# Gated attention with rotary scores, then a top-two routed expert feed-forward

A Trainium2 kernel in raw Bass, and a series of changes to it. Each change is traced through the code, then its result is given.

The kernel runs five engine programs that are ordered by counting semaphores. Over eight batches, `pipeline` overlaps three stages: normalisation and projection, then attention with squared-ReLU scores, the gate and a second normalisation, then the router and a scatter of token rows into per-expert regions of `slots`. Vector computes tables that map 72 blocks of 128 rows to experts, and the sync engine loads each block into one of four slots of `xb`. Tensor, ACT and Vector carry a block through both expert matmuls, and Pool scatters the scaled result from `yb` to `y2`. At the end the two expert rows of each token are loaded into `fin` and added into `acc`, which is stored as the output.

## The inputs

The reference program's inputs, by name, type and shape:

~~~text
L0_attn_x: float32 [8, 512, 128]
L0_attn_g: float32 [1]
L0_attn_uv_w: float32 [640, 128]
L0_attn_gamma: float32 [2, 128]
L0_attn_beta: float32 [2, 128]
L0_attn_w_rel: float32 [255]
L0_attn_o_w: float32 [128, 256]
L0_attn_res_scale: float32 [128]
L0_ffn_gamma: float32 [128]
L0_ffn_beta: float32 [128]
L0_ffn_Wr: float32 [128, 8]
L0_ffn_br: float32 [8]
L0_ffn_W1: float32 [8, 128, 512]
L0_ffn_b1: float32 [8, 512]
L0_ffn_W2: float32 [8, 512, 128]
L0_ffn_b2: float32 [8, 128]
~~~

## The kernel

This version passes the check below. Parts that the changes do not touch are left out, as marked.

~~~python
import concourse.bass as bass
from concourse import mybir
from contextlib import ExitStack
BATCH, L, D, S, E = 8, 512, 128, 128, 256
NE, F, TOPK = 8, 512, 2
P = 128
T = L // P
NT = BATCH * T
ROWS = BATCH * L
REGION = ROWS + P
SLOTS = NE * REGION + P
NBLK = -(-(ROWS * TOPK // P + NE - 1) // 4) * 4
RW = D + 2
NOWHERE = ROWS * TOPK + 808
EPS = 1e-5
POOL0, ROPE, SOFT, TOP, POS = 17, 4, 8, 3, 8
TAIL_AT, TAB, C_ROW = 2, 16, 5
HALF = S // 2
def build_layer(nc, x, g, uv_w, gamma, beta, w_rel, o_w, res_scale, ffn_gamma, ffn_beta,
                Wr, br, W1, b1, W2, b2, rope_cos, rope_sin, out):
    f32, u32, i32 = mybir.dt.float32, mybir.dt.uint32, mybir.dt.int32
    ALU = mybir.AluOpType
    ACT = mybir.ActivationFunctionType
    AX = mybir.AxisListType.X
    slots = nc.dram_tensor("slots", [SLOTS, RW], f32).ap()
    y2 = nc.dram_tensor("y2", [ROWS * TOPK, D], f32).ap()
    w_long = nc.dram_tensor("w_long", [1, 2 * L - 1], f32).ap()
    NREL = w_rel.shape[1]
    ctx = ExitStack()
    with ctx:
        def sb(name, shape, dt=f32):
            return ctx.enter_context(nc.sbuf_tensor(name, shape, dt))
        def sem(name):
            return ctx.enter_context(nc.semaphore(name))
        def ps(name, shape):
            return ctx.enter_context(nc.psum_tensor(name, shape, f32))
        B_xT, B_m = ps("B_xT", [P, 512]), ps("B_m", [P, 512])
        B_uv, B_S, B_o = ps("B_uv", [P, 1024]), ps("B_S", [P, 2, 512]), ps("B_o", [P, 1024])
        B_T = (B_xT[:, 0:P], B_m[:, 0:P])
# ... lines 40 to 59 left out
        G = sb("G", [P, 7 * P])
# ... lines 61 to 64 left out
        RA = sb("RA", [P, 2, L])
        RB = sb("RB", [P, 2, L])
        RC = sb("RC", [P, 2, L])
# ... lines 68 to 109 left out
        K = sb("K", [P, T, L])
# ... lines 111 to 145 left out
        tail_pos = sb("tail_pos", [P, NE], u32)
        ge = sb("ge", [P, NBLK, NE])
        gen = sb("gen", [P, NBLK, NE])
        blk_e = sb("blk_e", [P, NBLK])
        blk_s = sb("blk_s", [P, NBLK])
        blk_r = sb("blk_r", [P, NBLK])
        blk_r2 = sb("blk_r2", [P, NBLK])
        row_tab = sb("row_tab", [P, NBLK], i32)
        w_tab = sb("w_tab", [P, NBLK], i32)
        d_tab = sb("d_tab", [P, NBLK], i32)
        xb = sb("xb", [P, 4, RW])
        xbT = sb("xbT", [P, 2, P])
        h, hT = K[:, 0:2, :], K[:, 2:4, :]
        yd = sb("yd", [P, 2, D])
        yb = sb("yb", [P, 4, D])
        fin = W1s[:, :].rearrange("p (n t k d) -> p n t k d", n=4, t=T, k=TOPK)
        s_dve0 = sem("setup_dve_step")
        s_ld_uvw, s_ld_small, s_ld_skew = sem("uvw_loaded"), sem("small_loaded"), sem("skew_loaded")
        s_w_row, s_ld_rope, s_ld_rep, s_ld_w = sem("bias_row_filled"), sem("rope_loaded"), sem("rep_loaded"), sem("experts_loaded")
        s_pool0 = sem("pool_constants")
        s_wT_ps, s_wT = sem("weights_transposed_psum"), sem("weights_transposed")
        s_rt = sem("rope_tables_step")
        s_c_ps, s_c = sem("c_psum"), sem("c_step")
        x_loaded = sem("x_loaded")
# ... lines 170 to 174 left out
        s_ps, s_evac, k_ready = sem("scores_ps"), sem("scores_biased"), sem("k_ready")
        av_ps, gated, ow_ps, x1_ready = sem("av_ps"), sem("gated"), sem("ow_ps"), sem("x1_ready")
        ln2_step, ln2_var, ln2_rstd = sem("ln2_step"), sem("ln2_var"), sem("ln2_rstd")
        ln2_done = sem("ln2_done")
        xn_step, acc_ready = sem("xn_step"), sem("acc_ready")
        xnT_ps, xnT_ready, logit_ps = sem("xnT_ps"), sem("xnT_ready"), sem("logit_ps")
        soft_step, exp_done = sem("softmax_step"), sem("exp_done")
        top_step, prefix_ps, pos_step = sem("top_step"), sem("prefix_ps"), sem("pos_step")
        scattered = sem("scattered")
        cnt_ps, tab_step, tails = sem("count_ps"), sem("table_step"), sem("tails_zeroed")
        blk_loaded = [sem(f"blk_loaded{n}") for n in range(4)]
        blk_stored = [sem(f"blk_stored{n}") for n in range(4)]
        xbT_ps, xbT_ready = sem("xbT_ps"), sem("xbT_ready")
        h_ps, h_ready = sem("h_ps"), sem("h_ready")
        hT_ps, hT_ready = sem("hT_ps"), sem("hT_ready")
        y_ps, yd_ready, y_ready = sem("y_ps"), sem("yd_ready"), sem("y_ready")
        fin_loaded = [sem(f"fin_loaded{n}") for n in range(4)]
        fin_step = sem("fin_step")
        stored = sem("stored")
        takes_wait = {e.engine: sem(f"takes_wait_{n}") for n, e in
                      enumerate((nc.vector, nc.gpsimd, nc.sync))}
        block = ctx.enter_context(nc.Block())
        def after(eng, s, value):
            if not isinstance(value, int) or value > 0:
                eng.wait_ge(s, value)
        def tok(b):
            return bass.ds(b * T, T)
        def apart(eng):
            eng.sem_inc(takes_wait[eng.engine], 1)
        def pipeline(eng):
            yield 0, None, None
            yield 1, 0, None
            yield 2, 1, 0
            with eng.Fori(2, BATCH - 1) as i:
                yield i + 1, i, i - 1
            yield None, BATCH - 1, BATCH - 2
            yield None, None, BATCH - 1
        def over_blocks(eng, first):
            for n in range(first, 4):
                yield n, n
            with eng.Fori(4, NBLK - 4, 4) as i:
                for k in range(4):
                    yield i + k, 4 + k
            for n in range(NBLK - 4, NBLK + 2):
                yield n, n
        def slot_count(n, m):
            return 16 * (m // 4 + 1) + 4 * (n - m)
        @block.sync
        def _(sp):
            sp.dma_start(uvw_raw[:, :, :], uv_w.rearrange("(c p) d -> p c d", p=P)).then_inc(s_ld_uvw, 16)
            def load_x(b):
                sp.dma_start(x_all[:, b * T:(b + 1) * T, :],
                             x[b, :, :].rearrange("(t p) d -> p t d", p=P)).then_inc(x_loaded, 16)
                sp.wait_ge(x_loaded, 16 * (b + 1))
            load_x(0)
            sp.dma_start(cosT[:, :], rope_cos).then_inc(s_ld_rope, 16)
            sp.dma_start(sinT[:, :], rope_sin).then_inc(s_ld_rope, 16)
            load_x(1)
            sp.dma_start(W1s[:, :].rearrange("p (e f) -> p e f", e=NE),
                         W1.rearrange("e h f -> h e f")).then_inc(s_ld_w, 16)
            sp.dma_start(W2s[:, :].rearrange("p (e c d) -> p e c d", e=NE, c=T),
                         W2.rearrange("e (c p) d -> p e c d", p=P)).then_inc(s_ld_w, 16)
            for b in range(2, BATCH):
                load_x(b)
            sp.dma_start(b1_rows[:, :], b1.rearrange("e (c p) -> (e c) p", p=P)).then_inc(s_ld_w, 16)
            sp.dma_start(b2_row[:, :], b2.rearrange("e d -> (e d)").unsqueeze(0)).then_inc(s_ld_w, 16)
            sp.wait_ge(res_step, 2 * BATCH)
            sp.wait_ge(xs_ready, BATCH)
            sp.dma_start(b1_rep, b1.rearrange("e f -> (e f)").partition_broadcast(P)).then_inc(s_ld_w, 16)
            sp.wait_ge(scattered, 16 * TOPK * T * BATCH)
            sp.wait_ge(tails, 16 * (NE + 1))
            sp.wait_ge(tab_step, TAB)
            def load_block(n, k):
                row = sp.value_load(row_tab[0:1, bass.ds(n, 1)], min_val=0, max_val=SLOTS - P)
                sp.dma_start(xb[:, k, :], slots[bass.ds(row, P), :]).then_inc(blk_loaded[k], 16)
            for n in range(4):
                load_block(n, n)
            with sp.Fori(1, NBLK // 4) as q:
                for k in range(4):
                    n = q * 4 + k
                    sp.wait_ge(y_ready, n - 3)
                    apart(sp)
                    sp.wait_ge(blk_stored[k], q * 16)
                    apart(sp)
                    load_block(n, k)
            for k in range(4):
                sp.wait_ge(blk_stored[k], 16 * (NBLK // 4))
            for b in range(BATCH):
                if b >= 4:
                    sp.wait_ge(fin_step, 2 * (b - 4) + 2)
                sp.dma_start(fin[:, b % 4].rearrange("p t k d -> p t (k d)"), y2[b * L * TOPK:(b + 1) * L * TOPK, :].rearrange(
                    "(t p k) d -> p t (k d)", p=P, k=TOPK)).then_inc(fin_loaded[b % 4], 16)
        @block.gpsimd
        def _(pool):
            pool.memset(ones[:, :], 1.0).then_inc(s_pool0, 1)
            pool.memset(ident[:, :], 0.0).then_inc(s_pool0, 1)
            pool.memset(flip[:, :], 0.0).then_inc(s_pool0, 1)
            pool.memset(minus_half[:, :], -0.5).then_inc(s_pool0, 1)
            pool.memset(upto[:, :, :], 1.0).then_inc(s_pool0, 1)
            pool.memset(zrow[:, :], 0.0).then_inc(s_pool0, 1)
            pool.iota(iota8[:, :], [[1, NE]], 0, 0, allow_small_or_imprecise_dtypes=True).then_inc(s_pool0, 1)
            pool.iota(region8[:, :], [[REGION, NE]], 0, 0, allow_small_or_imprecise_dtypes=True).then_inc(s_pool0, 1)
            pool.iota(tail8[:, :], [[REGION, NE]], 0, 1, allow_small_or_imprecise_dtypes=True).then_inc(s_pool0, 1)
            pool.iota(blk_id[:, :], [[1, NBLK]], 0, 0, allow_small_or_imprecise_dtypes=True).then_inc(s_pool0, 1)
            pool.iota(blk128[:, :], [[P, NBLK]], 0, 0, allow_small_or_imprecise_dtypes=True).then_inc(s_pool0, 1)
            pool.iota(dest[:, :, :], [[1, TOPK], [TOPK * P, T]], 0, TOPK,
                      allow_small_or_imprecise_dtypes=True).then_inc(s_pool0, 1)
            pool.wait_ge(s_pool0, 12)
            pool.affine_select(out=ident[:, :], in_=ident[:, :], compare_op=ALU.not_equal, fill=1.0,
                               base=0, pattern=[[-1, P]], channel_multiplier=1).then_inc(s_pool0, 1)
            pool.affine_select(out=flip[:, :], in_=flip[:, :], compare_op=ALU.not_equal, fill=1.0,
                               base=1 - P, pattern=[[1, P]], channel_multiplier=1).then_inc(s_pool0, 1)
            pool.affine_select(out=before[:, :], in_=ones[:, :], compare_op=ALU.is_gt, fill=0.0,
                               base=0, pattern=[[1, P]], channel_multiplier=-1).then_inc(s_pool0, 1)
            pool.affine_select(out=upto[:, :, :], in_=upto[:, :, :], compare_op=ALU.is_ge, fill=0.0,
                               base=0, pattern=[[1, NE], [-1, NE]], channel_multiplier=0).then_inc(s_pool0, 1)
            pool.memset(zrow[:, D:D + 1].bitcast(u32), NOWHERE).then_inc(s_pool0, 1)
            pool.wait_ge(s_pool0, POOL0)
            pool.dma_start(slots[NE * REGION:SLOTS, :], zrow[:, :]).then_inc(tails, 16)
            pool.wait_ge(s_ld_rep, 16 * 4)
            def ln1_pow(b):
                pool.wait_ge(ln1_var, b + 1)
                pool.tensor_tensor(rs1[:, :, :], pw1[:, :, :],
                                   minus_half[:, :].rearrange("p (a t) -> p a t", a=2),
                                   ALU.pow).then_inc(ln1_rstd, 1)
            def residual(b):
                pool.wait_ge(z_ready, b + 1)
                pool.tensor_tensor(z[:, :, :], z[:, :, :], res_rep[:, :].unsqueeze(1).broadcast_to([P, T, D]),
                                   ALU.mult).then_inc(res_step, 1)
                pool.wait_ge(res_step, 2 * b + 1)
                after(pool, x1_ready, b)
                pool.tensor_tensor(res[:, :, :], z[:, :, :], x_all[:, tok(b), :], ALU.add).then_inc(res_step, 1)
            def ln2_pow(b):
                pool.wait_ge(ln2_var, b + 1)
                pool.tensor_tensor(rs2[:, :, :], pw2[:, :, :],
                                   minus_half[:, :].rearrange("p (a t) -> p a t", a=2),
                                   ALU.pow).then_inc(ln2_rstd, 1)
            def rows_and_acc(b):
                pool.wait_ge(ln2_done, 2 * b + 1)
                pool.tensor_tensor(xg2[:, :, :], xs2[:, :, :], fg_rep[:, :].unsqueeze(1).broadcast_to([P, T, D]),
                                   ALU.mult).then_inc(xn_step, 1)
                pool.wait_ge(xn_step, 3 * b + 1)
                after(pool, scattered, 16 * TOPK * T * b)
                for k in range(TOPK):
                    pool.tensor_tensor(rows[:, k, :, 0:D], xg2[:, :, :],
                                       fb_rep[:, :].unsqueeze(1).broadcast_to([P, T, D]),
                                       ALU.add).then_inc(xn_step, 1)
                pool.wait_ge(ln2_done, 2 * b + 2)
                pool.tensor_tensor(acc[:, tok(b), :], x1[:, :, :], y[:, :, :], ALU.add).then_inc(acc_ready, 1)
            def scatter(b):
                pool.wait_ge(pos_step, POS * (b + 1))
                pool.wait_ge(xn_step, 3 * (b + 1))
                apart(pool)
                for k in range(TOPK):
                    for t in range(T):
                        c = k * T + t
                        pool.indirect_dma_start(
                            out=slots, out_offset=bass.IndirectOffsetOnAxis(ap=pos[:, c:c + 1], axis=0),
                            in_=rows[:, k, t, :], in_offset=None).then_inc(scattered, 16)
            for p, a, r in pipeline(pool):
                if p is not None:
                    ln1_pow(p)
# ... lines 337 to 343 left out
                if p is not None and a is not None:
                    residual(p)
            pool.wait_ge(tab_step, TAIL_AT)
            for e in range(NE):
                pool.indirect_dma_start(
                    out=slots, out_offset=bass.IndirectOffsetOnAxis(ap=tail_pos[:, e:e + 1], axis=0),
                    in_=zrow[:, :], in_offset=None).then_inc(tails, 16)
            def put(n, k):
                pool.wait_ge(y_ready, n + 1)
                apart(pool)
                pool.indirect_dma_start(
                    out=y2, out_offset=bass.IndirectOffsetOnAxis(ap=xb[:, k % 4, D:D + 1].bitcast(u32), axis=0),
                    in_=yb[:, k % 4, :], in_offset=None, bounds_check=ROWS * TOPK - 1,
                    oob_is_err=False).then_inc(blk_stored[k % 4], 16)
            with pool.Fori(0, NBLK // 4) as q:
                for k in range(4):
                    put(q * 4 + k, k)
        @block.scalar
        def _(act):
            act.dma_start(w_row[:, 0:NREL], w_rel).then_inc(s_ld_skew, 16)
            act.dma_start(ow_raw[:, :], o_w).then_inc(s_ld_uvw, 16)
            with nc.allow_non_contiguous_dma(reason="512 words, once"):
                for n, w in enumerate((gamma, beta)):
                    wt = w.rearrange("k s -> s k")
                    act.dma_start(gb[:, n, 0, :], wt).then_inc(s_ld_small, 16)
                    act.dma_start(gb[0:HALF, n, 1, :], wt[HALF:S, :]).then_inc(s_ld_small, 16)
                    act.dma_start(gb[HALF:S, n, 1, :], wt[0:HALF, :]).then_inc(s_ld_small, 16)
                act.dma_start(g_col[:, :], g.partition_broadcast(P)).then_inc(s_ld_small, 16)
                act.dma_start(wr_sb[:, :], Wr).then_inc(s_ld_small, 16)
            act.wait_ge(s_w_row, 1)
            act.dma_start(w_long, w_row[:, :]).then_inc(s_ld_skew, 16)
            act.wait_ge(s_ld_skew, 32)
            act.dma_start(w_skew[:, :], bass.AP(tensor=w_long.tensor, offset=0,
                                                ap=[[1, P], [1, 7 * P]])).then_inc(s_ld_skew, 16)
            act.dma_start(res_rep[:, :], res_scale.partition_broadcast(P)).then_inc(s_ld_rep, 16)
            act.dma_start(fg_rep[:, :], ffn_gamma.partition_broadcast(P)).then_inc(s_ld_rep, 16)
            act.dma_start(fb_rep[:, :], ffn_beta.partition_broadcast(P)).then_inc(s_ld_rep, 16)
            act.dma_start(br_rep[:, :], br.partition_broadcast(P)).then_inc(s_ld_rep, 16)
            def evac_xT(b):
                act.wait_ge(xT_ps, b + 1)
                after(act, proj_ps, 3 * b)
                nc.scalar.activation(xT[:, :], B_xT[:, :], ACT.Copy).then_inc(xT_ready, 1)
            def tanhs(b):
                for n, (th, ps) in enumerate(((th_u, B_uv), (th_b, B_xT), (th_v, B_uv))):
                    act.wait_ge(proj_ps, 3 * b + n + 1)
                    after(act, silu_done, 3 * b + n - 2)
                    nc.scalar.activation(th[:, :], ps[:, :], ACT.Tanh, scale=0.5).then_inc(tanh_done, 1)
            def evac_xnT(b):
                act.wait_ge(xnT_ps, b + 1)
                after(act, logit_ps, b)
                nc.scalar.activation(xnT[:, :], B_m[:, :], ACT.Copy).then_inc(xnT_ready, 1)
            def exps(b):
                act.wait_ge(soft_step, SOFT * b + 3)
                nc.scalar.activation(ex[:, :, :], lm[:, :, :], ACT.Exp).then_inc(exp_done, 1)
            for p, a, r in pipeline(act):
                if r is not None:
                    evac_xnT(r)
                if p is not None:
                    evac_xT(p)
                if r is not None:
                    exps(r)
                if p is not None:
                    tanhs(p)
            for n, m in over_blocks(act, -1):
                if m + 1 < NBLK:
                    act.wait_ge(xbT_ps, n + 2)
                    after(act, h_ps, n)
                    nc.scalar.activation(xbT[:, (m + 1) % 2, :], B_T[(m + 1) % 2], ACT.Copy).then_inc(xbT_ready, 1)
                if 0 <= m - 1 < NBLK:
                    act.wait_ge(hT_ps, n)
                    after(act, y_ps, n - 2)
                    nc.scalar.activation(hT[:, (m - 1) % 2, :], B_hT[(m - 1) % 2], ACT.Relu).then_inc(hT_ready, 1)
            for b in range(BATCH):
                act.wait_ge(fin_step, 2 * b + 2)
                act.dma_start(out[b, :, :].rearrange("(t p) d -> p t d", p=P), acc[:, b * T:(b + 1) * T, :]).then_inc(stored, 16)
            act.wait_ge(stored, 16 * BATCH)
        @block.tensor
        def _(te):
            te.wait_ge(s_pool0, POOL0)
            te.wait_ge(s_ld_uvw, 32)
            for c in range(4):
# ... lines 425 to 436 left out
            def transpose_x(b):
                te.wait_ge(xs_ready, b + 1)
                after(te, silu_done, 3 * b - 1)
                for t in range(T):
                    last = nc.tensor.transpose(B_xT[:, t * P:(t + 1) * P], xs[:, t, :], ident[:, :])
                last.then_inc(xT_ps, 1)
            def project(b):
# ... lines 444 to 448 left out
                last.then_inc(proj_ps, 1)
                nc.tensor.matmul(B_xT[:, :], uvT[:, 4 * P:5 * P], xT[:, :], start=True, stop=True).then_inc(proj_ps, 1)
                te.wait_ge(silu_done, 3 * b + 1)
                for t in range(T):
# ... lines 453 to 455 left out
            def scores(b):
                te.wait_ge(rope_step, ROPE * (b + 1))
                for j in range(T):
                    after(te, s_evac, 4 * b + j - 1)
                    nc.tensor.matmul(B_S[:, j % 2, :], qk[:, 1, j * P:(j + 1) * P], qk[:, 0, :],
                                     start=True, stop=True).then_inc(s_ps, 1)
            def attend(b):
                te.wait_ge(silu_done, 3 * b + 3)
                after(te, gated, b)
                for j in range(T):
                    te.wait_ge(k_ready, 4 * b + j + 1)
                    for c in range(2):
                        last = nc.tensor.matmul(B_o[:, c * 512:(c + 1) * 512], v2[:, j, c * P:(c + 1) * P],
                                                K[:, j, :], start=(j == 0), stop=(j == T - 1))
                last.then_inc(av_ps, 1)
            def output(b):
                te.wait_ge(gated, b + 1)
                after(te, pos_step, POS * (b - 1) + 1)
                for t in range(T):
                    for c in range(2):
                        last = nc.tensor.matmul(B_m[:, t * P:(t + 1) * P], go[:, c, t * P:(t + 1) * P], owT[:, c, :],
                                                start=(c == 0), stop=(c == 1))
                last.then_inc(ow_ps, 1)
            def transpose_xn(b):
                te.wait_ge(x1_ready, b + 1)
                te.wait_ge(xn_step, 3 * b + 2)
                for t in range(T):
                    last = nc.tensor.transpose(B_m[:, t * P:(t + 1) * P], rows[:, 0, t, 0:D], ident[:, :])
                last.then_inc(xnT_ps, 1)
            def router(b):
                te.wait_ge(xnT_ready, b + 1)
                for t in range(T):
                    last = nc.tensor.matmul(B_m[:, t * NE:(t + 1) * NE], xnT[:, t * P:(t + 1) * P], wr_sb[:, :],
                                            start=True, stop=True)
                last.then_inc(logit_ps, 1)
            def prefix(b):
                te.wait_ge(top_step, TOP * (b + 1))
                nc.tensor.matmul(B_m[:, 0:T * NE], before[:, :], sel[:, :, :], start=True, stop=False)
                for t in range(T - 1):
                    nc.tensor.matmul(B_m[:, (t + 1) * NE:T * NE], ones[:, :],
                                     sel[:, t, :].unsqueeze(1).broadcast_to([P, T - 1 - t, NE]),
                                     start=False, stop=False, skip_group_check=True)
                last = nc.tensor.matmul(B_m[:, 0:T * NE], ones[:, :], selcum[:, :].unsqueeze(1).broadcast_to([P, T, NE]),
                                        start=False, stop=True)
                last.then_inc(prefix_ps, 1)
            for p, a, r in pipeline(te):
                if a is not None:
                    scores(a)
                if r is not None:
                    transpose_xn(r)
                if p is not None:
                    transpose_x(p)
                if r is not None:
# ... lines 509 to 515 left out
                if a is not None:
                    output(a)
            te.wait_ge(pos_step, POS * BATCH)
            nc.tensor.matmul(B_m[:, 0:NE], ones[:, :], selcum[:, :], start=True, stop=True).then_inc(cnt_ps, 1)
            te.wait_ge(s_ld_w, 16 * 5)
            te.wait_ge(silu_done, 3 * BATCH)
            nc.tensor.transpose(B_xT[:, 0:NE * T], b1_rows[:, :], ident[0:NE * T, 0:NE * T]).then_inc(s_c_ps, 1)
            te.wait_ge(s_c, 1)
            for e in range(NE):
# ... lines 525 to 530 left out
            for n in range(2):
                last = nc.tensor.matmul(B_o[:, n * 512:(n + 1) * 512], ones[0:1, :],
                                        t3[0:1, :, :].rearrange("p k l -> p (k l)")[:, n * 512:(n + 1) * 512],
                                        start=True, stop=True)
            last.then_inc(s_c_ps, 1)
            te.wait_ge(s_c, C_ROW + 1)
            te.wait_ge(tab_step, TAB)
            for n, m in over_blocks(te, -1):
                if m + 1 < NBLK:
                    te.wait_ge(blk_loaded[(m + 1) % 4], slot_count(n + 1, m + 1))
                    after(te, xbT_ready, n)
                    nc.tensor.transpose(B_T[(m + 1) % 2], xb[:, (m + 1) % 4, 0:D], ident[:, :]).then_inc(xbT_ps, 1)
                if 0 <= m < NBLK:
                    w = te.value_load(w_tab[0:1, bass.ds(n, 1)], min_val=0, max_val=(NE - 1) * F)
                    te.wait_ge(xbT_ready, n + 1)
                    after(te, h_ready, n - 1)
                    nc.tensor.matmul(B_h[m % 2], xbT[:, m % 2, :], W1s[:, bass.ds(w, F)],
                                     start=True, stop=True).then_inc(h_ps, 1)
                if 0 <= m - 1 < NBLK:
                    te.wait_ge(h_ready, n)
                    after(te, hT_ready, n - 2)
# ... lines 552 to 564 left out
        def _(dve):
            def chain(s, total, b):
                count = [0]
                def link(ins, wait=True):
                    count[0] += 1
                    assert count[0] <= total
                    ins.then_inc(s, 1)
                    if wait:
                        dve.wait_ge(s, total * b + count[0])
                return link
            tt, ts, stt = nc.vector.tensor_tensor, nc.vector.tensor_scalar, nc.vector.scalar_tensor_tensor
            cp, red = nc.vector.tensor_copy, nc.vector.tensor_reduce
            nc.vector.memset(selcum[:, :], 0.0).then_inc(s_dve0, 1)
            dve.wait_ge(s_ld_skew, 16)
            cp(w_row[:, NREL:], w_row[:, NREL - 1:NREL].broadcast_to([1, 2 * L - 1 - NREL])).then_inc(s_w_row, 1)
            dve.wait_ge(s_ld_small, 16 * 8)
            dve.wait_ge(s_ld_rope, 32)
            count = [0]
            def rt(ins):
                count[0] += 1
                ins.then_inc(s_rt, 1)
                dve.wait_ge(s_rt, count[0])
# ... lines 587 to 593 left out
            cp(owT[:, :, :], B_uv[:, 640:896].rearrange("p (c d) -> p c d", c=2)).then_inc(s_wT, 1)
            dve.wait_ge(s_wT_ps, 2)
            cp(G[:, :], B_o[:, 0:7 * P]).then_inc(s_wT, 1)
            def ln1_stats(b):
                link = chain(ln1_step, 3, b)
                dve.wait_ge(x_loaded, 16 * b + 16)
                for t in range(T):
                    last = nc.vector.bn_stats(st1[:, t, :], x_all[:, bass.ds(b * T + t, 1), :].rearrange("p a d -> p (a d)"))
                link(last)
                apart(dve)
                for t in range(T):
                    last = nc.vector.bn_aggr(mv1[:, t, :], st1[:, t, :])
                link(last)
                ts(pw1[:, 0, :], mv1[:, :, 1], EPS, None, ALU.add)
                link(ts(c1[:, :], mv1[:, :, 1], EPS * EPS, EPS ** 3, ALU.mult, ALU.add))
                tt(pw1[:, 1, :], mv1[:, :, 1], c1[:, :], ALU.max).then_inc(ln1_var, 1)
            def ln1_apply(b):
                dve.wait_ge(ln1_rstd, b + 1)
                ts(rg[:, :], rs1[:, 1, :], g_col[:, :], None, ALU.mult).then_inc(rg_ready, 1)
                after(dve, res_step, 2 * b - 1)
                for t in range(T):
                    last = ts(z[:, t, :], x_all[:, bass.ds(b * T + t, 1), :].rearrange("p a d -> p (a d)"),
                              mv1[:, t, 0:1], rs1[:, 0, t:t + 1], ALU.subtract, ALU.mult)
                last.then_inc(z_ready, 1)
                dve.wait_ge(rg_ready, b + 1)
                after(dve, xT_ps, b)
                for t in range(T):
                    last = ts(xs[:, t, :], x_all[:, bass.ds(b * T + t, 1), :].rearrange("p a d -> p (a d)"),
                              mv1[:, t, 0:1], rg[:, t:t + 1], ALU.subtract, ALU.mult)
                last.then_inc(xs_ready, 1)
            def silu(b):
                after(dve, av_ps, b)
                after(dve, gated, b)
                after(dve, rope_step, ROPE * b)
                for n, (o, th, ps) in enumerate(((u2[:, :], th_u, B_uv), (base2[:, :], th_b, B_xT),
                                                 (v2[:, :, :].rearrange("p t e -> p (t e)"), th_v, B_uv))):
                    dve.wait_ge(tanh_done, 3 * b + n + 1)
                    stt(o, th[:, :], 1.0, ps[:, :], ALU.add, ALU.mult).then_inc(silu_done, 1)
            def rope(b):
                link = chain(rope_step, ROPE, b)
                both = [P, 2, L]
                dve.wait_ge(silu_done, 3 * b + 2)
                cp(bsw[0:HALF, :], base2[HALF:S, :])
                cp(bsw[HALF:S, :], base2[0:HALF, :]).then_inc(bsw_ready, 1)
                link(tt(t1[:, :, :], RA[:, :, :], base2[:, :].unsqueeze(1).broadcast_to(both), ALU.mult), wait=False)
                dve.wait_ge(bsw_ready, b + 1)
                link(tt(t2[:, :, :], RB[:, :, :], bsw[:, :].unsqueeze(1).broadcast_to(both), ALU.mult))
                link(tt(t3[:, :, :], t2[:, :, :], RC[:, :, :], ALU.add))
                after(dve, s_ps, 4 * b)
                link(tt(qk[:, :, :], t1[:, :, :], t3[:, :, :], ALU.add), wait=False)
            def kernel_values(b, j):
                dve.wait_ge(s_ps, 4 * b + j + 1)
                stt(s_sb[:, j % 2, :], B_S[:, j % 2, :], 1.0, G[:, (3 - j) * P:(3 - j) * P + L],
                    ALU.mult, ALU.add).then_inc(s_evac, 1)
                dve.wait_ge(s_evac, 4 * b + j + 1)
                if j == 0:
                    after(dve, av_ps, b)
                stt(K[:, j, :], s_sb[:, j % 2, :], 0.0, s_sb[:, j % 2, :], ALU.max, ALU.mult).then_inc(k_ready, 1)
            def gate(b):
                dve.wait_ge(av_ps, b + 1)
                after(dve, ow_ps, b)
                tt(go[:, :, :], B_o[:, :].rearrange("p (c l) -> p c l", c=2),
                   u2[:, :].rearrange("p (c l) -> p c l", c=2), ALU.mult).then_inc(gated, 1)
            def ln2(b):
                link = chain(ln2_step, 2, b)
                dve.wait_ge(ow_ps, b + 1)
                dve.wait_ge(res_step, 2 * b + 2)
                after(dve, acc_ready, b)
                stt(x1[:, :, :], B_m[:, :].rearrange("p (t d) -> p t d", t=T), 1.0 / (4 * S), res[:, :, :],
                    ALU.mult, ALU.add).then_inc(x1_ready, 1)
                dve.wait_ge(x1_ready, b + 1)
                for t in range(T):
                    last = nc.vector.bn_stats(st2[:, t, :], x1[:, t, :])
                link(last)
                apart(dve)
                for t in range(T):
                    last = nc.vector.bn_aggr(mv2[:, t, :], st2[:, t, :])
                link(last)
                ts(pw2[:, 0, :], mv2[:, :, 1], EPS, None, ALU.add)
                ts(pw2[:, 1, :], mv2[:, :, 1], 1.0 + EPS, EPS * EPS, ALU.mult, ALU.add).then_inc(ln2_var, 1)
                dve.wait_ge(ln2_rstd, b + 1)
                after(dve, xn_step, 3 * b)
                for t in range(T):
                    last = ts(xs2[:, t, :], x1[:, t, :], mv2[:, t, 0:1], rs2[:, 1, t:t + 1], ALU.subtract, ALU.mult)
# ... lines 678 to 681 left out
            def softmax(b):
                link = chain(soft_step, SOFT, b)
                dve.wait_ge(logit_ps, b + 1)
                tne = [P, T, NE]
                link(tt(lg[:, :, :], B_m[:, 0:T * NE].rearrange("p (t e) -> p t e", t=T),
                        br_rep[:, :].unsqueeze(1).broadcast_to(tne), ALU.add))
                link(red(mx[:, :], lg[:, :, :], AX, ALU.max))
                link(tt(lm[:, :, :], lg[:, :, :], mx[:, :].unsqueeze(2).broadcast_to(tne), ALU.subtract), wait=False)
                dve.wait_ge(exp_done, b + 1)
                link(red(sm[:, :], ex[:, :, :], AX, ALU.add))
                link(nc.vector.reciprocal(ri[:, :], sm[:, :]))
                link(tt(pr[:, :, :], ex[:, :, :], ri[:, :].unsqueeze(2).broadcast_to(tne), ALU.mult))
                apart(dve)
                for t in range(T):
                    last = nc.vector.max(p8[:, t, :], pr[:, t, :])
                link(last)
                apart(dve)
                for t in range(T):
                    last = nc.vector.max_index(i8[:, t, :], p8[:, t, :], pr[:, t, :])
                link(last)
            def top(b):
                link = chain(top_step, TOP, b)
                ktne = [P, TOPK, T, NE]
                link(cp(idf[:, :, :], i8[:, :, 0:TOPK].rearrange("p t k -> p k t")))
                link(tt(pick[:, :, :, :], iota8[:, :].unsqueeze(1).unsqueeze(1).broadcast_to(ktne),
                        idf[:, :, :].unsqueeze(3).broadcast_to(ktne), ALU.is_equal))
                link(tt(sel[:, :, :], pick[:, 0, :, :], pick[:, 1, :, :], ALU.add), wait=False)
            def positions(b):
                link = chain(pos_step, POS, b)
                dve.wait_ge(prefix_ps, b + 1)
                link(tt(pe[:, :, :], B_m[:, 0:T * NE].rearrange("p (t e) -> p t e", t=T),
                        region8[:, :].unsqueeze(1).broadcast_to([P, T, NE]), ALU.add))
                link(red(ssum[:, :], sel[:, :, :].rearrange("p t e -> p e t"), AX, ALU.add), wait=False)
                link(tt(prod[:, :, :, :], pick[:, :, :, :], pe[:, :, :].unsqueeze(1).broadcast_to([P, TOPK, T, NE]),
                        ALU.mult))
                link(red(posf[:, :], prod[:, :, :, :].rearrange("p k t e -> p (k t) e"), AX, ALU.add))
                link(tt(selcum[:, :], selcum[:, :], ssum[:, :], ALU.add))
                after(dve, scattered, 16 * TOPK * T * b)
                link(cp(pos[:, :], posf[:, :]), wait=False)
                cp(rows[:, :, :, D:D + 1].bitcast(u32).rearrange("p k t a -> p k (t a)"), dest[:, :, :])
                link(cp(rows[:, :, :, D + 1:D + 2].rearrange("p k t a -> p k (t a)"),
                        p8[:, :, 0:TOPK].rearrange("p t k -> p k t")))
                link(ts(dest[:, :, :], dest[:, :, :], float(L * TOPK), None, ALU.add))
            dve.wait_ge(s_dve0, 1)
            dve.wait_ge(s_pool0, POOL0)
            dve.wait_ge(s_ld_rep, 16 * 4)
            for p, a, r in pipeline(dve):
# ... lines 729 to 757 left out
            def tab(ins):
                count[0] += 1
                ins.then_inc(tab_step, 1)
                dve.wait_ge(tab_step, count[0])
                return count[0]
# ... lines 763 to 780 left out
            dve.wait_ge(s_c_ps, 1)
            ts(b1T[:, :], B_xT[:, 0:NE * T], 0.0, None, ALU.max).then_inc(s_c, 1)
            dve.wait_ge(s_c_ps, 2)
            count[0] = 1
            def cst(ins):
                count[0] += 1
                ins.then_inc(s_c, 1)
                dve.wait_ge(s_c, count[0])
                return count[0]
# ... lines 790 to 797 left out
            for n, m in over_blocks(dve, 0):
                if 0 <= m < NBLK:
                    w = dve.value_load(w_tab[0:1, bass.ds(n, 1)], min_val=0, max_val=(NE - 1) * F)
                    dve.wait_ge(h_ps, n + 1)
                    after(dve, hT_ps, n - 1)
                    tt(h[:, m % 2, :], B_h[m % 2], b1_rep[:, bass.ds(w, F)], ALU.add).then_inc(h_ready, 1)
                if 0 <= m - 2 < NBLK:
                    d = dve.value_load(d_tab[0:1, bass.ds(n - 2, 1)], min_val=0, max_val=(NE - 1) * D)
                    dve.wait_ge(y_ps, n - 1)
                    tt(yd[:, m % 2, :], B_y[m % 2], d_rep[:, bass.ds(d, D)], ALU.add).then_inc(yd_ready, 1)
                    dve.wait_ge(yd_ready, n - 1)
                    ts(yb[:, (m - 2) % 4, :], yd[:, m % 2, :], xb[:, (m - 2) % 4, D + 1:D + 2], None,
                       ALU.mult).then_inc(y_ready, 1)
            dve.wait_ge(acc_ready, BATCH)
            for b in range(BATCH):
                dve.wait_ge(fin_loaded[b % 4], 16 * (b // 4 + 1))
                a = acc[:, b * T:(b + 1) * T, :]
                tt(a, a, fin[:, b % 4, :, 0, :], ALU.add).then_inc(fin_step, 1)
                dve.wait_ge(fin_step, 2 * b + 1)
                tt(a, a, fin[:, b % 4, :, 1, :], ALU.add).then_inc(fin_step, 1)
_INS = ["L0_attn_x", "L0_attn_g", "L0_attn_uv_w", "L0_attn_gamma", "L0_attn_beta", "L0_attn_w_rel",
        "L0_attn_o_w", "L0_attn_res_scale", "L0_ffn_gamma", "L0_ffn_beta", "L0_ffn_Wr", "L0_ffn_br",
        "L0_ffn_W1", "L0_ffn_b1", "L0_ffn_W2", "L0_ffn_b2"]
def rope_tables():
    import numpy as np
    inv_freq = np.float32(10000.0) ** (np.arange(HALF, dtype=np.float32) / np.float32(HALF))
    angle = (np.arange(L, dtype=np.float32)[None, :] * inv_freq[:, None]).astype(np.float64)
    cos, sin = np.cos(angle).astype(np.float32), np.sin(angle).astype(np.float32)
    return np.concatenate([cos, cos]), np.concatenate([-sin, sin])
def kernel(**inputs):
# ... lines 828 to 834 left out
    args = [nc.dram_tensor(name, a.shape, mybir.dt.from_np(a.dtype), kind="ExternalInput").ap()
            for name, a in arrays.items()]
    out = nc.dram_tensor("out", (BATCH, L, D), mybir.dt.float32, kind="ExternalOutput").ap()
# ... lines 838 to 841 left out
~~~

## The check

Each version is built for the chip and then run in the instruction-level simulator with its race detector on. The run must end, and the outputs must be finite and agree with the reference within bounds. A version can fail by a data race (a PSUM bank conflict among them), a semaphore race, a deadlock, NaN or inf, wrong values, a read of memory that it has not written, or a refusal by the build. The simulator fills memory that was never written with NaN and refuses most reads of bytes that still belong to an earlier tile.

## Change 1, to the kernel above

~~~diff
--- before.py
+++ after.py
@@ -191,8 +191,6 @@
         fin_loaded = [sem(f"fin_loaded{n}") for n in range(4)]
         fin_step = sem("fin_step")
         stored = sem("stored")
-        takes_wait = {e.engine: sem(f"takes_wait_{n}") for n, e in
-                      enumerate((nc.vector, nc.gpsimd, nc.sync))}
         block = ctx.enter_context(nc.Block())
         def after(eng, s, value):
             if not isinstance(value, int) or value > 0:
@@ -200,7 +198,7 @@
         def tok(b):
             return bass.ds(b * T, T)
         def apart(eng):
-            eng.sem_inc(takes_wait[eng.engine], 1)
+            eng.wait_ge(s_pool0, POOL0)
         def pipeline(eng):
             yield 0, None, None
             yield 1, 0, None
@@ -253,9 +251,7 @@
                 for k in range(4):
                     n = q * 4 + k
                     sp.wait_ge(y_ready, n - 3)
-                    apart(sp)
                     sp.wait_ge(blk_stored[k], q * 16)
-                    apart(sp)
                     load_block(n, k)
             for k in range(4):
                 sp.wait_ge(blk_stored[k], 16 * (NBLK // 4))
@@ -491,12 +487,12 @@
             def prefix(b):
                 te.wait_ge(top_step, TOP * (b + 1))
                 nc.tensor.matmul(B_m[:, 0:T * NE], before[:, :], sel[:, :, :], start=True, stop=False)
+                last = nc.tensor.matmul(B_m[:, 0:T * NE], ones[:, :], selcum[:, :].unsqueeze(1).broadcast_to([P, T, NE]),
+                                        start=False, stop=False, skip_group_check=True)
                 for t in range(T - 1):
-                    nc.tensor.matmul(B_m[:, (t + 1) * NE:T * NE], ones[:, :],
-                                     sel[:, t, :].unsqueeze(1).broadcast_to([P, T - 1 - t, NE]),
-                                     start=False, stop=False, skip_group_check=True)
-                last = nc.tensor.matmul(B_m[:, 0:T * NE], ones[:, :], selcum[:, :].unsqueeze(1).broadcast_to([P, T, NE]),
-                                        start=False, stop=True)
+                    last = nc.tensor.matmul(B_m[:, (t + 1) * NE:T * NE], ones[:, :],
+                                            sel[:, t, :].unsqueeze(1).broadcast_to([P, T - 1 - t, NE]),
+                                            start=False, stop=(t == T - 2), skip_group_check=True)
                 last.then_inc(prefix_ps, 1)
             for p, a, r in pipeline(te):
                 if a is not None:
@@ -623,8 +619,6 @@
                 last.then_inc(xs_ready, 1)
             def silu(b):
                 after(dve, av_ps, b)
-                after(dve, gated, b)
-                after(dve, rope_step, ROPE * b)
                 for n, (o, th, ps) in enumerate(((u2[:, :], th_u, B_uv), (base2[:, :], th_b, B_xT),
                                                  (v2[:, :, :].rearrange("p t e -> p (t e)"), th_v, B_uv))):
                     dve.wait_ge(tanh_done, 3 * b + n + 1)
@@ -808,7 +802,6 @@
                     dve.wait_ge(yd_ready, n - 1)
                     ts(yb[:, (m - 2) % 4, :], yd[:, m % 2, :], xb[:, (m - 2) % 4, D + 1:D + 2], None,
                        ALU.mult).then_inc(y_ready, 1)
-            dve.wait_ge(acc_ready, BATCH)
             for b in range(BATCH):
                 dve.wait_ge(fin_loaded[b % 4], 16 * (b // 4 + 1))
                 a = acc[:, b * T:(b + 1) * T, :]
~~~

The change removes the `takes_wait` semaphores, turns `apart` into a wait on `s_pool0`, reorders the matmuls in `prefix`, and drops the `apart` calls in the sync loop and waits in `silu` and before the final sums. Two things are to be checked: whether every column of `B_m` that `positions` reads is a complete, closed sum at `prefix_ps`, and whether Pool's last write of `acc` is ordered before the final `tt` reads it.

`prefix` still opens with a `start=True` matmul over columns 0 to 31 of `B_m`. The `selcum` matmul adds to all 32, and the loop adds to columns 8–31, 16–31 and 24–31, its last matmul incrementing `prefix_ps`. Matmuls complete in program order, so every term is in by then. The last matmul, the one with `stop=True`, writes columns 24–31 alone, but the Trainium skill, "PSUM — Partial Sum Buffer", states that the closing flag has no effect on the chip. On the chip the sums are whole.

Pool's `rows_and_acc(7)` raises `acc_ready` to 8, while `after(dve, acc_ready, b)` in `ln2` asks for 7 in batch 7. The last `acc` write is unordered, a fault met only after all blocks.

An earlier one is in `silu`. `gate(0)` reads `u2`, then increments `gated`. `silu(1)` overwrites `u2` after `av_ps` ≥ 1 and `tanh_done` ≥ 4. `gate(0)` itself starts on that `av_ps`, and the fourth tanh waits for `proj_ps` and `silu_done`. Neither carries the end of `gate(0)`, so the write of `u2` races with that read.

Verdict: it fails with a data race.

Result: the version failed with a data race.

~~~text
RaceCondition: Single-core race (core 0)
WRITE(u2) without proper synchronization with prior op READ(u2) which is DVE instruction #71, but this WRITE is only synchronized with DVE instructions through #70.
Prior Instruction I-2057 : DVE TensorTensor wait:S[av_ps]>=1 out=[dt.float32@go_set:[[1024, 128], [1, 1024]]] in=[dt.float32@B_o_set:[[1024, 128], [1, 1024]], dt.float32@u2_set:[[1024, 128], [1, 1024]]] op=AluOpType.mult  update:S[gated]++1
[cut]
~~~

## Change 2, to the kernel above

~~~diff
--- before.py
+++ after.py
@@ -808,7 +808,6 @@
                     dve.wait_ge(yd_ready, n - 1)
                     ts(yb[:, (m - 2) % 4, :], yd[:, m % 2, :], xb[:, (m - 2) % 4, D + 1:D + 2], None,
                        ALU.mult).then_inc(y_ready, 1)
-            dve.wait_ge(acc_ready, BATCH)
             for b in range(BATCH):
                 dve.wait_ge(fin_loaded[b % 4], 16 * (b // 4 + 1))
                 a = acc[:, b * T:(b + 1) * T, :]
~~~

The change removes the Vector engine's wait for `acc_ready` to reach `BATCH` ahead of the final sums into `acc`. Two things are to be checked: whether the last batch's `acc` write in `rows_and_acc` is ordered before the final `tt` that reads it, and whether the chain behind `fin_loaded`, through `scattered`, `tails` and `blk_stored`, carries the completion of Pool's `acc` writes.

`rows_and_acc(b)` on Pool waits for `ln2_done` ≥ 2b + 2, writes `acc[:, tok(b), :]` and increments `acc_ready`, to 8 for batch 7. On Vector, `after(dve, acc_ready, b)` in `ln2` asks for 7 when b = 7. That orders batches 0 to 6 before the final `tt`. For batch 7 the wait that is left is `fin_loaded[3]` ≥ 32.

Behind `fin_loaded[3]` the sync engine has waited for `scattered`, `tails` and 18 × 16 = 288 on each `blk_stored[k]`. `scatter(7)` waits for `xn_step` ≥ 24, which the `rows` additions complete just ahead of the `acc` addition. `put` waits for `y_ready`, a Vector count.

Sharing Pool's queue does not help: the Trainium skill, "GPSIMD Engine Reference", states that completion gates what waits on an instruction's semaphore and does not hold back the next Pool instruction. The expert phase lies between in time, but no count carries the write. The `tt` for batch 7 reads `acc` in a race with it.

Verdict: it fails with a data race.

Result: the version failed with a data race.

~~~text
RaceCondition: Single-core race (core 0)
READ(acc) without proper synchronization with prior op WRITE(acc) which is Pool instruction #143, but this READ is only synchronized with Pool instructions through #142.
Prior Instruction I-482 :  PL TensorTensor wait:S[ln2_done]>=16 out=[dt.float32@acc_set+3584:[[4096, 128], [1, 512]]] in=[dt.float32@x1_set:[[512, 128], [1, 512]], dt.float32@y_set:[[512, 128], [1, 512]]] op=AluOpType.add  update:S[acc_ready]++1
Current Instruction I-3163 : DVE TensorTensor wait:S[fin_loaded3]>=32 out=[dt.float32@acc_set+3584:[[4096, 128], [1, 512]]] in=[dt.float32@acc_set+3584:[[4096, 128], [1, 512]], dt.float32@W1s_set+3072:[[4096, 128], [256, 4], [1, 128]]] op=AluOpType.add  update:S[fin_step]++1
~~~

## Change 3, to the kernel above

~~~diff
--- before.py
+++ after.py
@@ -191,8 +191,6 @@
         fin_loaded = [sem(f"fin_loaded{n}") for n in range(4)]
         fin_step = sem("fin_step")
         stored = sem("stored")
-        takes_wait = {e.engine: sem(f"takes_wait_{n}") for n, e in
-                      enumerate((nc.vector, nc.gpsimd, nc.sync))}
         block = ctx.enter_context(nc.Block())
         def after(eng, s, value):
             if not isinstance(value, int) or value > 0:
@@ -200,7 +198,7 @@
         def tok(b):
             return bass.ds(b * T, T)
         def apart(eng):
-            eng.sem_inc(takes_wait[eng.engine], 1)
+            eng.wait_ge(s_pool0, POOL0)
         def pipeline(eng):
             yield 0, None, None
             yield 1, 0, None
@@ -253,9 +251,7 @@
                 for k in range(4):
                     n = q * 4 + k
                     sp.wait_ge(y_ready, n - 3)
-                    apart(sp)
                     sp.wait_ge(blk_stored[k], q * 16)
-                    apart(sp)
                     load_block(n, k)
             for k in range(4):
                 sp.wait_ge(blk_stored[k], 16 * (NBLK // 4))
~~~

The change deletes the `takes_wait` semaphores, makes `apart` a wait for `s_pool0` to reach `POOL0`, and removes both `apart(sp)` calls from the block-loading loop. Two things are to be checked: whether the adjacent waits on `y_ready` and `blk_stored[k]` build and both hold before `load_block`, and whether each instruction behind a remaining `apart` can follow two successive waits.

In the sync loop `sp.wait_ge(y_ready, n - 3)` and `sp.wait_ge(blk_stored[k], q * 16)` are now adjacent. Each is a statement of its own in the engine's stream. The same engine already passes `scattered`, `tails` and `tab_step` in a row, and `transpose_x` sets two loop-valued waits side by side. With n = 4q + k, the first requires block n − 4 to be scaled, the second the slot's q stores to have landed. `load_block` then refills `xb[:, k, :]` after its data, weight and index columns have been used.

`s_pool0` receives 12 increments from six memsets and six iotas, then four from the selects and one from the `zrow` memset: 17, which is `POOL0`. On the way Pool waits for its own 12.

The remaining `apart` calls, in `scatter`, `put`, `ln1_stats`, `ln2` and twice in `softmax`, become extra waits on that count. The waits on `pos_step`, `xn_step` and `y_ready` and those inside `link` stay where they were, and each must pass before the next instruction. Both places hold.

Verdict: it passes the check.

Result: the version passed the check.

## Change 4, to the kernel above

~~~diff
--- before.py
+++ after.py
@@ -200,7 +200,7 @@
         def tok(b):
             return bass.ds(b * T, T)
         def apart(eng):
-            eng.sem_inc(takes_wait[eng.engine], 1)
+            eng.wait_ge(s_pool0, POOL0)
         def pipeline(eng):
             yield 0, None, None
             yield 1, 0, None
~~~

The change makes `apart` wait for `s_pool0` to reach `POOL0` where it had incremented the calling engine's `takes_wait` semaphore. Two things are to be checked: whether the run of waits on `y_ready`, `s_pool0` and `blk_stored[k]` ahead of `load_block` builds and holds in full, and whether `s_pool0` reaches `POOL0` without depending on any engine that calls `apart`.

Before `load_block(n, k)` the sync loop now waits for `y_ready` ≥ n − 3, `s_pool0` ≥ 17, `blk_stored[k]` ≥ 16q and `s_pool0` ≥ 17 again. Each `wait_ge` is a separate step of the stream. Ahead of the loop the same engine already passes `scattered`, `tails` and `tab_step` in succession, and `residual` on Pool places two loop-valued waits side by side. Increments only raise these counts, so a wait that has passed stays true while the next is taken. When the load is issued, block n − 4 of the slot has been scaled and stored.

Pool makes all the `s_pool0` increments: six memsets and six iotas give 12, four selects and the `zrow` memset bring 17. The one wait among them, `pool.wait_ge(s_pool0, 12)`, is met by Pool's own first twelve.

Pool calls `apart` in `scatter` and `put`, both behind its own `pool.wait_ge(s_pool0, POOL0)`. Vector and the sync engine call it too, but add nothing to that count. No call of `apart` waits for an increment that stands behind it in its own stream, and the added waits pass.

Verdict: it passes the check.

Result: the version passed the check.

## Change 5, to the kernel above

~~~diff
--- before.py
+++ after.py
@@ -9,7 +9,8 @@
 ROWS = BATCH * L
 REGION = ROWS + P
 SLOTS = NE * REGION + P
-NBLK = -(-(ROWS * TOPK // P + NE - 1) // 4) * 4
+NSLOT = 8
+NBLK = -(-(ROWS * TOPK // P + NE - 1) // NSLOT) * NSLOT
 RW = D + 2
 NOWHERE = ROWS * TOPK + 808
 EPS = 1e-5
@@ -153,11 +154,11 @@
         row_tab = sb("row_tab", [P, NBLK], i32)
         w_tab = sb("w_tab", [P, NBLK], i32)
         d_tab = sb("d_tab", [P, NBLK], i32)
-        xb = sb("xb", [P, 4, RW])
+        xb = sb("xb", [P, NSLOT, RW])
         xbT = sb("xbT", [P, 2, P])
         h, hT = K[:, 0:2, :], K[:, 2:4, :]
         yd = sb("yd", [P, 2, D])
-        yb = sb("yb", [P, 4, D])
+        yb = u2[:, :].rearrange("p (n d) -> p n d", n=NSLOT)
         fin = W1s[:, :].rearrange("p (n t k d) -> p n t k d", n=4, t=T, k=TOPK)
         s_dve0 = sem("setup_dve_step")
         s_ld_uvw, s_ld_small, s_ld_skew = sem("uvw_loaded"), sem("small_loaded"), sem("skew_loaded")
@@ -182,8 +183,8 @@
         top_step, prefix_ps, pos_step = sem("top_step"), sem("prefix_ps"), sem("pos_step")
         scattered = sem("scattered")
         cnt_ps, tab_step, tails = sem("count_ps"), sem("table_step"), sem("tails_zeroed")
-        blk_loaded = [sem(f"blk_loaded{n}") for n in range(4)]
-        blk_stored = [sem(f"blk_stored{n}") for n in range(4)]
+        blk_loaded = [sem(f"blk_loaded{n}") for n in range(NSLOT)]
+        blk_stored = [sem(f"blk_stored{n}") for n in range(NSLOT)]
         xbT_ps, xbT_ready = sem("xbT_ps"), sem("xbT_ready")
         h_ps, h_ready = sem("h_ps"), sem("h_ready")
         hT_ps, hT_ready = sem("hT_ps"), sem("hT_ready")
@@ -210,15 +211,15 @@
             yield None, BATCH - 1, BATCH - 2
             yield None, None, BATCH - 1
         def over_blocks(eng, first):
-            for n in range(first, 4):
+            for n in range(first, NSLOT // 2):
                 yield n, n
-            with eng.Fori(4, NBLK - 4, 4) as i:
-                for k in range(4):
-                    yield i + k, 4 + k
-            for n in range(NBLK - 4, NBLK + 2):
+            with eng.Fori(NSLOT // 2, NBLK - NSLOT // 2 - NSLOT + 1, NSLOT) as i:
+                for k in range(NSLOT):
+                    yield i + k, NSLOT // 2 + k
+            for n in range(NBLK - NSLOT // 2, NBLK + 2):
                 yield n, n
         def slot_count(n, m):
-            return 16 * (m // 4 + 1) + 4 * (n - m)
+            return 16 * (m // NSLOT + 1) + 16 // NSLOT * (n - m)
         @block.sync
         def _(sp):
             sp.dma_start(uvw_raw[:, :, :], uv_w.rearrange("(c p) d -> p c d", p=P)).then_inc(s_ld_uvw, 16)
@@ -247,18 +248,18 @@
             def load_block(n, k):
                 row = sp.value_load(row_tab[0:1, bass.ds(n, 1)], min_val=0, max_val=SLOTS - P)
                 sp.dma_start(xb[:, k, :], slots[bass.ds(row, P), :]).then_inc(blk_loaded[k], 16)
-            for n in range(4):
+            for n in range(NSLOT):
                 load_block(n, n)
-            with sp.Fori(1, NBLK // 4) as q:
-                for k in range(4):
-                    n = q * 4 + k
-                    sp.wait_ge(y_ready, n - 3)
+            with sp.Fori(1, NBLK // NSLOT) as q:
+                for k in range(NSLOT):
+                    n = q * NSLOT + k
+                    sp.wait_ge(y_ready, n - NSLOT + 1)
                     apart(sp)
                     sp.wait_ge(blk_stored[k], q * 16)
                     apart(sp)
                     load_block(n, k)
-            for k in range(4):
-                sp.wait_ge(blk_stored[k], 16 * (NBLK // 4))
+            for k in range(NSLOT):
+                sp.wait_ge(blk_stored[k], 16 * (NBLK // NSLOT))
             for b in range(BATCH):
                 if b >= 4:
                     sp.wait_ge(fin_step, 2 * (b - 4) + 2)
@@ -352,12 +353,12 @@
                 pool.wait_ge(y_ready, n + 1)
                 apart(pool)
                 pool.indirect_dma_start(
-                    out=y2, out_offset=bass.IndirectOffsetOnAxis(ap=xb[:, k % 4, D:D + 1].bitcast(u32), axis=0),
-                    in_=yb[:, k % 4, :], in_offset=None, bounds_check=ROWS * TOPK - 1,
-                    oob_is_err=False).then_inc(blk_stored[k % 4], 16)
-            with pool.Fori(0, NBLK // 4) as q:
-                for k in range(4):
-                    put(q * 4 + k, k)
+                    out=y2, out_offset=bass.IndirectOffsetOnAxis(ap=xb[:, k, D:D + 1].bitcast(u32), axis=0),
+                    in_=yb[:, k, :], in_offset=None, bounds_check=ROWS * TOPK - 1,
+                    oob_is_err=False).then_inc(blk_stored[k], 16)
+            with pool.Fori(0, NBLK // NSLOT) as q:
+                for k in range(NSLOT):
+                    put(q * NSLOT + k, k)
         @block.scalar
         def _(act):
             act.dma_start(w_row[:, 0:NREL], w_rel).then_inc(s_ld_skew, 16)
@@ -537,9 +538,9 @@
             te.wait_ge(tab_step, TAB)
             for n, m in over_blocks(te, -1):
                 if m + 1 < NBLK:
-                    te.wait_ge(blk_loaded[(m + 1) % 4], slot_count(n + 1, m + 1))
+                    te.wait_ge(blk_loaded[(m + 1) % NSLOT], slot_count(n + 1, m + 1))
                     after(te, xbT_ready, n)
-                    nc.tensor.transpose(B_T[(m + 1) % 2], xb[:, (m + 1) % 4, 0:D], ident[:, :]).then_inc(xbT_ps, 1)
+                    nc.tensor.transpose(B_T[(m + 1) % 2], xb[:, (m + 1) % NSLOT, 0:D], ident[:, :]).then_inc(xbT_ps, 1)
                 if 0 <= m < NBLK:
                     w = te.value_load(w_tab[0:1, bass.ds(n, 1)], min_val=0, max_val=(NE - 1) * F)
                     te.wait_ge(xbT_ready, n + 1)
@@ -806,7 +807,7 @@
                     dve.wait_ge(y_ps, n - 1)
                     tt(yd[:, m % 2, :], B_y[m % 2], d_rep[:, bass.ds(d, D)], ALU.add).then_inc(yd_ready, 1)
                     dve.wait_ge(yd_ready, n - 1)
-                    ts(yb[:, (m - 2) % 4, :], yd[:, m % 2, :], xb[:, (m - 2) % 4, D + 1:D + 2], None,
+                    ts(yb[:, (m - 2) % NSLOT, :], yd[:, m % 2, :], xb[:, (m - 2) % NSLOT, D + 1:D + 2], None,
                        ALU.mult).then_inc(y_ready, 1)
             dve.wait_ge(acc_ready, BATCH)
             for b in range(BATCH):
~~~

The change raises the block slots from four to `NSLOT = 8`, rewrites the block loops and counts to match, and makes `yb` a view of `u2`. Two things are to be checked: whether every access to `u2` by `silu` and `gate` is finished before the first write of `yb`, and whether `over_blocks` and `slot_count` give each block its right slot and `blk_loaded` count.

`silu` writes `u2` and `gate` reads it, each eight times; `u2` has 1024 columns, so eight slots of 128 fit. `attend(7)` waits for `silu_done` ≥ 24, `gate(7)` for `av_ps` ≥ 8, and `output(7)` on Tensor for `gated` ≥ 8. Tensor reaches the block loop after `output(7)`, and Vector waits there for `h_ps` ≥ 1 at n = 0, while its first write of `yb` comes at n = 2. All use of `u2` by the batches is over by then.

`NBLK` is 72. `over_blocks` yields up to 3, then `Fori(4, 61, 8)` makes 8 trips covering 4 to 67, then 68 to 73. In trip j, n − m = 8j, so m and n name the same slot. `slot_count` gives 16((m + 1) // 8 + 1) + 16j, which is 16 for each load of that slot up to block n + 1.

The sync engine refills slot k for n = 8q + k after `y_ready` ≥ n − 7 and `blk_stored[k]` ≥ 16q, and ends on 9 × 16 = 144 per slot, as many as `put` delivers.

Verdict: it passes the check.

Result: the version passed the check.

## Change 6, to the kernel above

~~~diff
--- before.py
+++ after.py
@@ -253,7 +253,6 @@
                 for k in range(4):
                     n = q * 4 + k
                     sp.wait_ge(y_ready, n - 3)
-                    apart(sp)
                     sp.wait_ge(blk_stored[k], q * 16)
                     apart(sp)
                     load_block(n, k)
~~~

The change removes the `apart(sp)` call between the waits on `y_ready` and `blk_stored[k]` in the block-loading loop and keeps the one after them. Two things are to be checked: whether the two waits, now adjacent and with loop-dependent values, build and both take effect, and whether `load_block` overwrites `xb[:, k, :]` only after all reads of that slot's earlier block are finished.

`sp.wait_ge(y_ready, n - 3)` is now followed at once by `sp.wait_ge(blk_stored[k], q * 16)`, then `apart(sp)` and `load_block(n, k)`. The removed call incremented `takes_wait` and waited for nothing. `transpose_x` and `residual` already put loop-valued waits next to each other, and the sync engine passes three in a row before this loop. Its stream goes on only when both conditions have been met.

Slot k holds block n − 4 before block n. Three engines read it: Tensor transposes columns 0 to 127, Vector's `ts` takes the weight in column `D + 1`, and Pool's `put` takes row indices from column `D`.

`y_ready` ≥ n − 3 is reached when the `ts` of block n − 4 has completed, and that product rests on the block's transpose through `xbT_ps`, `h_ps`, `hT_ps` and `y_ps`. With n = 4q + k, slot k has had q stores of 16 increments, and a DMA's full 16 means its data has landed, so `blk_stored[k]` ≥ 16q covers the indices. All three reads precede the overwrite.

Verdict: it passes the check.

Result: the version passed the check.
